# A change to a kernel

A Trainium2 kernel in raw Bass. Each change is traced through the code before it is run; then its result is given, and at the end why.

## The inputs

From the reference program:

~~~python
kernel_name = 'mk_xattn_ffn_d4_seqx_r8_7e9906'
~~~

The reference program's inputs, by name, type and shape:

~~~text
x: float32 [8, 128, 256]
ctx_2048: float32 [8, 128, 256]
L0_xattn_ln_w: float32 [256]
L0_xattn_ln_b: float32 [256]
L0_xattn_wq: float32 [2048, 256]
L0_xattn_wq_scale: float32 []
L0_xattn_q_in_scale: float32 [256]
L0_xattn_wqx: float32 [2048, 256]
L0_xattn_wqx_scale: float32 []
L0_xattn_qx_in_scale: float32 [256]
L0_xattn_wk: float32 [1024, 256]
L0_xattn_wk_scale: float32 []
L0_xattn_k_in_scale: float32 [256]
L0_xattn_wv: float32 [1024, 256]
L0_xattn_wv_scale: float32 []
L0_xattn_v_in_scale: float32 [256]
L0_xattn_w_kv_x: float32 [2048, 256]
L0_xattn_qln_w: float32 [128]
L0_xattn_qln_b: float32 [128]
L0_xattn_kln_w: float32 [128]
L0_xattn_kln_b: float32 [128]
L0_xattn_qxln_w: float32 [128]
L0_xattn_qxln_b: float32 [128]
L0_xattn_kxln_w: float32 [128]
L0_xattn_kxln_b: float32 [128]
L0_xattn_wproj: float32 [256, 4096]
L0_xattn_proj_w_scale: float32 []
L0_xattn_proj_in_scale: float32 []
L0_xattn_proj_smooth: float32 [4096]
L0_ffn_gate_weight: float32 [32, 256]
L0_ffn_gate_up_proj: float32 [32, 192, 256]
L0_ffn_down_proj: float32 [32, 256, 96]
L0_ffn_layer_alpha: float32 []
L1_xattn_q_w: float32 [256, 2048]
L1_xattn_q_b: float32 [2048]
L1_xattn_k_w: float32 [256, 2048]
L1_xattn_k_b: float32 [2048]
L1_xattn_v_w: float32 [256, 2048]
L1_xattn_v_b: float32 [2048]
L1_xattn_ki_w: float32 [256, 2048]
L1_xattn_ki_b: float32 [2048]
L1_xattn_vi_w: float32 [256, 2048]
L1_xattn_vi_b: float32 [2048]
L1_xattn_o_w: float32 [2048, 256]
L1_xattn_o_b: float32 [256]
L1_xattn_nq_s: float32 [2048]
L1_xattn_nkt_s: float32 [2048]
L1_xattn_nki_s: float32 [2048]
L1_ffn_Wr: float32 [256, 8]
L1_ffn_br: float32 [8]
L1_ffn_Wd: float32 [8, 256, 16]
L1_ffn_bd: float32 [8, 16]
L1_ffn_Wu: float32 [8, 16, 256]
L1_ffn_bu: float32 [8, 256]
L2_xattn_Wh: float32 [2, 128, 128]
L2_xattn_wg_w: float32 [256, 256]
L2_xattn_wo_w: float32 [256, 256]
L2_xattn_gn_gamma: float32 [256]
L2_xattn_gn_beta: float32 [256]
L2_ffn_w1: float32 [1024, 256]
L2_ffn_w2: float32 [256, 1024]
L3_xattn_Wq: float32 [256, 2048]
L3_xattn_Wk: float32 [256, 512]
L3_xattn_Wv: float32 [256, 512]
L3_xattn_Wo: float32 [2048, 256]
L3_xattn_q_norm_w: float32 [128]
L3_xattn_k_norm_w: float32 [128]
L3_ffn_gate_w: float32 [8, 256]
L3_ffn_w1: float32 [8, 256, 176]
L3_ffn_w2: float32 [8, 176, 256]
L3_ffn_w3: float32 [8, 256, 176]
L3_ffn_sw1: float32 [256, 176]
L3_ffn_sw2: float32 [176, 256]
L3_ffn_sw3: float32 [256, 176]
~~~

## The kernel

This version passes the check below. Parts that the changes do not touch are left out, as marked.

~~~python
from contextlib import ExitStack, contextmanager
import concourse.bass as bass
import numpy as np
from concourse import mybir
from concourse.alu_op_type import AluOpType as ALU
F32 = mybir.dt.float32
F32R = mybir.dt.float32r
BF16 = mybir.dt.bfloat16
U16 = mybir.dt.uint16
ACT = mybir.ActivationFunctionType
X = mybir.AxisListType.X
P = 128
TILES = 8
# ... lines 14 to 21 left out
ROUND_INT = 1.5 * 2.0 ** 23
EARLY, FIRST_UP = 2, 3
# ... lines 24 to 109 left out
def march(vts, steps, work):
    last = max(s for _, due in work for s in due)
    for g in range(vts * steps + last):
        for function, due in work:
            for k, s in enumerate(due):
                b, left = divmod(g - s, steps)
                if left == 0 and 0 <= b < vts:
                    function(b, k)
class Steady:
    def __init__(self, mem, name, per_tile, before=0):
        self.sem = mem.sem(name)
        self.per_tile, self.before = per_tile, before
# ... lines 122 to 126 left out
def layer0_attention(nc, top, res, w, before):
    PASSES, VTS = 2, 2 * TILES
    UNITS = [("k", 0), ("q", 0), ("k", 1), ("q", 1), ("v", 0), ("q", 2), ("v", 1), ("q", 3)]
    STEPS = len(UNITS)
    NORMED = [i for i, unit in enumerate(UNITS) if unit[0] != "v"]
    PLAIN = [i for i, unit in enumerate(UNITS) if unit[0] == "v"]
    QUERY = [i for i, unit in enumerate(UNITS) if unit[0] == "q"]
# ... lines 134 to 137 left out
    with phase_memory(nc, "l0a") as mem:
# ... lines 139 to 208 left out
        projected = Steady(mem, "l0a_projected", STEPS)
# ... lines 210 to 237 left out
        def bank_of(b, i):
            return proj_bank[(b * STEPS + i) % 3]
        at_norm, at_plain, at_query = NORMED, PLAIN, QUERY
        def later(due, n):
            return [s + n for s in due]
        LAST_X = TILES - 1
        F_TILE = VTS - 1
        F_ROWS_TILE, F_ROWS = VTS - 2, [8, 11, 12]
# ... lines 246 to 248 left out
        def in_tile(tile, function, due):
            def at_step(b, k):
                if b == tile:
                    function(k)
            return at_step, due
        EARLY = [(TILES, 1), (TILES, 2), (TILES + 1, 1), (TILES + 1, 2)]
        EARLY_TILE, EARLY_SCALE, EARLY_QUANT = 3, [5, 7, 23, 31], [6, 8, 24, 32]
# ... lines 256 to 290 left out
        def _(pe):
# ... lines 292 to 300 left out
            def project(b, i):
                kind, u = UNITS[i]
                core = b >= TILES
                G = b * STEPS + i
                if G >= 3:
                    pb, pi = divmod(G - 3, STEPS)
# ... lines 307 to 384 left out
            def first_up(k):
                if k == 0:
                    norm_done.wait(pe, norm_done.at(VTS - 1, NN))
                    values_done.wait(pe, values_done.at(VTS - 1, NV))
                    turned_out.wait(pe, turned_out.at(VTS - 1, NN))
# ... lines 390 to 398 left out
            march(VTS, STEPS, [(turn_probs, later(at_query, 7)), (score, later(at_query, 4)),
                               (mix, later(at_query, 8)), in_tile(F_TILE, turn_first, F_TURN),
                               in_tile(F_TILE, first_up, F_UP), (project_out, later(at_query, 11)),
                               (turn, later(at_norm, 3)), (project, range(STEPS))])
        @block.vector
        def _(v):
# ... lines 405 to 414 left out
            for i, (scale, weight) in enumerate((("qx", "wqx"), ("q", "wq"), ("k", "wk"), ("v", "wv"))):
                s = res.col(f"L0_xattn_{scale}_in_scale", 0, KC)
# ... lines 417 to 484 left out
            def quantise(b, i):
                b += 1
                if b == VTS or i >= quant_parts(b):
# ... lines 488 to 506 left out
            def row_max(b, a):
                scored.wait(v, scored.at(b, a + 1))
                v.tensor_reduce(neg_max[:, a, :], heads(score_bank), X, ALU.max, negate=True).then_inc(max_ready.sem, 1)
            def row_inverse(b, a):
# ... lines 511 to 552 left out
            march(VTS, STEPS, [(variance, later(at_norm, 1)), (row_inverse, later(at_query, 5)),
                               (row_max, later(at_query, 4)), (normalise, later(at_norm, 2)),
                               (add_to_x, [at_query[-1] + 11]), (swap_low, later(at_query, 3)),
                               (round_mixed, later(at_query, 8)), (prepare, range(STEPS)), (quantise, [4, 6, 8]),
                               in_tile(KV_TILE, centre_keys, KV_CENTRE), in_tile(KV_TILE, low_kv, KV_LOW),
                               in_tile(Q_TILE, centre_queries, Q_CENTRE),
                               in_tile(EARLY_TILE, quantise_early, EARLY_QUANT),
                               in_tile(F_ROWS_TILE, first_rows, F_ROWS)])
        @block.scalar
        def _(act):
# ... lines 563 to 566 left out
            for t in range(TILES):
                act.wait_ge(rows_turned, t + 1)
                for c in range(KC):
                    done = act.activation(ln_t[:, c, t * P:(t + 1) * P], proj_bank[t % 2][:, c * P:(c + 1) * P],
                                          ACT.Identity, scale=res.col("L0_xattn_ln_w", c), bias=res.col("L0_xattn_ln_b", c))
                done.then_inc(ln_ready, 1)
            act.wait_ge(scales_ready, 1)
            def high(n):
                kind, u, core = chunk_kind(n)
                cols = slice(u * BANK, (u + 1) * BANK)
                if kind == "v":
                    act.wait_ge(kv_loaded["v"], 32)
                    for c in range(KC):
                        done = act.activation(wv[0][:, c, cols], raw_kv["v"][:, c, cols], ACT.Copy,
                                              scale=in_scale[:, 3, c:c + 1])
# ... lines 582 to 594 left out
            def scale_part(b, i):
                core, t = divmod(b, TILES)
                for c in range(KC):
                    at = KC * (core + i) + c
                    done = act.activation(yq16[:, (KC * i + c) * P:(KC * i + c + 1) * P], ln_t[:, c, t * P:(t + 1) * P],
                                          ACT.Copy, scale=inv_in[:, at:at + 1])
                return done
            def scale_input(b, i):
                b += 1
                if b == VTS or i >= quant_parts(b):
# ... lines 605 to 609 left out
            def scale_early(k):
# ... lines 611 to 613 left out
            def square(b, n):
                projected.wait(act, projected.at(b, NORMED[n] + 1))
                var_ready.wait(act, b * NN + n)
                act.activation(squares[:, :, 0:P], heads(bank_of(b, NORMED[n])), ACT.Square, scale=float(P) ** -0.5)\
# ... lines 618 to 622 left out
            def keep_turned(b, n):
# ... lines 624 to 626 left out
                if kind == "q":
                    scored.wait(act, scored.at(b, u))
                    act.activation(q_t[:], turn_bank[:], ACT.Identity, scale=q_affine[:, core, 0:1],
                                   bias=q_affine[:, core, 1:2]).then_inc(turned_out.sem, 1)
                else:
                    scored.wait(act, scored.at(b - 1, 2 * u + 2))
                    name = "kln" if core else "kxln"
                    act.activation(k_t[:, u, :], turn_bank[:], ACT.Identity, scale=res.col(f"L0_xattn_{name}_w"),
                                   bias=res.col(f"L0_xattn_{name}_b")).then_inc(turned_out.sem, 1)
            def exponentials(b, a):
# ... lines 637 to 640 left out
                for h in range(HU):
                    done = act.activation(probs[:, a % 2, h * P:(h + 1) * P], score_bank[:, h * P:(h + 1) * P],
                                          ACT.Exp, bias=neg_max[:, a, h:h + 1], accum_out=row_sum[:, a, h:h + 1])
# ... lines 644 to 662 left out
            scale_input(-1, 0)
            high(0)
            def scale_probs(b, a):
                inv_ready.wait(act, inv_ready.at(b, a + 1))
                for h in range(HU):
                    pr = probs[:, a % 2, h * P:(h + 1) * P]
                    done = act.activation(pr, pr, ACT.Copy, scale=row_inv[:, a, h:h + 1])
                done.then_inc(probs_ready.sem, 1)
            def keep_first(k):
                act.wait_ge(f_turned, k + 1)
                act.wait_ge(p_low, 2 * NA)
# ... lines 674 to 684 stand in the diff
        @block.gpsimd
        def _(g):
            g.wait_ge(ready, 1)
            g.wait_ge(token_var_ready, 1)
            g.tensor_tensor(token_rstd[:], token_var[:], res.minus_half[:], ALU.pow).then_inc(token_rstd_ready, 1)
            def round_to(value, step, out, n, taken=None):
                g.drain()
                done = g.tensor_tensor(stepped[:, 0:n], value, step, ALU.add)
                if taken:
                    done.then_inc(taken, 1)
                g.drain()
                return g.tensor_tensor(out, stepped[:, 0:n], step, ALU.subtract)
            def quantise(b, i):
                b += 1
                if b == VTS or i >= quant_parts(b):
                    return
                quant_split.wait(g, quant_split.at(b, i + 1))
                projected.wait(g, projected.at(b - 2, STEPS))
# ... lines 703 to 735 left out
            march(VTS, STEPS, [(round_mixed, later(at_query, 9)), in_tile(F_ROWS_TILE, first_rstd, F_ROWS[0:1]), (rstd, later(at_norm, 1)),
                               in_tile(0, out_low_first, OUT_LOW), (quantise, [4, 6, 8]),
                               in_tile(EARLY_TILE, quantise_early, EARLY_QUANT),
                               in_tile(LAST_X, out_low_second, later(OUT_LOW, QUERY[0] + 11))])
class Gate:
    def __init__(self, mem, res, name, n, weights, norm, bank):
# ... lines 742 to 747 left out
        self.bias = None
# ... lines 749 to 762 left out
    def softmax(self, v, bias=None):
        v.wait_ge(self.logits_made, 1)
        logits = self.view()
        if bias is not None:
            row, number = bias
# ... lines 768 to 810 left out
def layer0_experts(nc, top, res, w, bias, before):
    E, NCH, INTER = 32, 24, 96
    HALVES, HALF = 2, 4 * P
    NF = HALVES * NCH
# ... lines 815 to 821 left out
    SHIFT, SHARE, MEMBERS, SCALED, FALLBACK, ACTIVE, SPLIT = ([min(s + 1, 6), s + 12] for s in range(7))
    TURN_WEIGHTS = [8, 19]
    PAIRS = [9, 10]
    NEXT_ROWS, NEXT = [NCH + LAG + 3, NCH + LAG + 4], [NCH + LAG + 5, NCH + LAG + 6]
    LATE = 4
    def once(steps, function):
        def at_step(b, _):
            if b in steps:
                function(steps.index(b))
        return at_step
    with phase_memory(nc, "l0f") as mem:
# ... lines 833 to 884 left out
        def _(pe):
# ... lines 886 to 950 left out
            march(NF, 1, [(once(LOGITS, gate_logits), [0]), (up_products, [0]), (once(TURN_WEIGHTS, turn_weights), [0]),
                          (once(PAIRS, turn_later), [0]), (down_products, [LAG + 1]),
                          (once(NEXT, turn_next), [0])])
            product_done.wait(pe, product_done.at(NF - 1, 1))
            pe.wait_ge(bias.ctx_loaded, 16)
            pe.wait_ge(res.loaded["l1_w_k"], 16)
            for u in range(EARLY_KEYS):
                key_products(pe, res, bias.ctx_pairs[:, 0, :, :], u, res.banks[u]).then_inc(bias.keys_made, 1)
        @block.scalar
        def _(act):
# ... lines 961 to 974 left out
            def exponentials(h):
# ... lines 976 to 1003 left out
            march(NF, 1, [(silu_of, [0]), (once(KEPT, keep_logits), [0]), (once(SHIFT, exponentials), [0]),
                          (once(TURN_WEIGHTS, keep_weights), [0]), (once(PAIRS, keep_later), [0]),
                          (spread_weights, [LAG - 2]), (once(NEXT, keep_next), [0])])
        @block.vector
        def _(v):
# ... lines 1009 to 1025 left out
            def shift_logits(h):
# ... lines 1027 to 1083 left out
            def finish_weights(h):
                if h > 0:
                    v.wait_ge(weight_turned, h)
                v.tensor_tensor(active[:], active[:], share[:], ALU.mult)
                v.drain()
                normalise(active[:], weight[:], 1e-12)
                v.engine_nop().then_inc(weight_ready, 1)
            def multiply(n, _):
# ... lines 1092 to 1116 left out
            march(NF, 1, [(weigh, [LAG]), (multiply, [0]), (once(SHIFT, shift_logits), [0]),
                          (once(ROWS, later_rows), [0]), (once(SHARE, share_probs), [0]),
                          (once(MEMBERS, find_members), [0]), (once(SCALED, find_active), [0]),
                          (once(FALLBACK, find_largest), [0]), (once(ACTIVE, add_fallback), [0]),
                          (once(SPLIT, finish_weights), [0]), (once([NCH - 1, NF - 1], add_to_x), [LAG + 1]),
                          (once(NEXT_ROWS, next_rows), [0])])
# ... lines 1123 to 1146 left out
def layer1_attention(nc, top, res, w, bias, before):
    EPS, PAIR = 1e-6, 2 * P
    PAIRS, GROUPS, NU, NA, HALF = TILES // 2, 4, 8, 8, 4 * P
    PERIODS = PAIRS + 1
    STEPS = 24
# ... lines 1152 to 1159 left out
    def later(due, n):
        return [s + n for s in due]
# ... lines 1162 to 1172 left out
    with phase_memory(nc, "l1a") as mem:
# ... lines 1174 to 1201 left out
        ctx_t = bias.ctx_pairs
# ... lines 1203 to 1245 left out
        def once(function):
            def in_first(p, k):
                if p == 0:
                    function(k)
            return in_first
# ... lines 1251 to 1299 left out
        def _(pe):
# ... lines 1301 to 1435 left out
            march(PERIODS, STEPS, [(score, SCORE), (mix, later(SCORE, 6)), (turn_probs, later(SCORE, 4)),
# ... lines 1437 to 1439 left out
                                   (project_out, later(SCORE, 7)), (project_l2_keys, L2_KEYS),
                                   (once(turn_late), LATE_TURN)])
        @block.vector
        def _(v):
# ... lines 1444 to 1447 left out
            v.wait_ge(bias.loaded, 32)
# ... lines 1449 to 1455 left out
            def keep_heads(kind, buf, p, u):
                if p == PAIRS:
                    return
                if ring_place(p, kind, u) < EARLY_KEYS:
                    v.wait_ge(bias.keys_made, u + 1)
# ... lines 1461 to 1469 left out
            def keep_queries(p, u):
                keep_heads("q", q_t, p, u)
            def keep_values(p, u):
# ... lines 1473 to 1479 left out
                v.tensor_tensor(v_slot(p, g, tt), ring_bank(p, "v", u)[:], bias.rows["v"][:, g * BANK:(g + 1) * BANK],
# ... lines 1481 to 1514 left out
            def row_max(period, j):
# ... lines 1516 to 1524 left out
            def row_inverse(p, j):
# ... lines 1526 to 1528 left out
            def steady_inverse(period, j):
                if 0 < period < PAIRS:
                    row_inverse(period - 1, j)
            def last_inverse(period, j):
                if period == PAIRS:
                    row_inverse(period - 1, j)
# ... lines 1535 to 1549 left out
            def add_to_x(period, _):
# ... lines 1551 to 1555 left out
                v.tensor_tensor(xt, xt, bias.rows["o"].unsqueeze(1).broadcast_to([P, 2, D]), ALU.add)
# ... lines 1557 to 1571 left out
            march(PERIODS, STEPS, [(row_max, SCORE), (steady_inverse, later(SCORE, 2)), (key_variance, later(KEY_SUM, 0)),
                                   (f_variance, [STEPS - 8]), (f_row, [STEPS - 6 + t for t in range(F_TILES)]),
                                   (make_diag, later(KEY_SUM, 2)), (query_variance, QUERY_SUM),
                                   (query_scale, later(QUERY_SUM, 2)), (keep_keys, KEYS), (keep_queries, QUERIES),
                                   (keep_values, VALUES), (normalise_keys, [20, 21, 22, 23]),
                                   (last_inverse, SCORE), (l3_variance, L3_KEYS), (keep_l3_keys, L3_TURNED),
                                   (normalise_l3_rows, later(L3_KEYS, 1)), (once(late_rows), LATE_ROWS),
                                   (add_to_x, [SCORE[-1] + 8])])
        @block.scalar
        def _(act):
# ... lines 1582 to 1607 left out
            def square_l3_keys(p, t):
                if p == PAIRS:
# ... lines 1610 to 1613 left out
                    act.activation(l3_squares[:, :, 0:P], heads(ring_bank(p, "k3", t)), ACT.Square, scale=SCALE).then_inc(l3_squared.sem, 1)
            def exponentials(period, j):
# ... lines 1616 to 1621 left out
                for h in range(HU):
                    done = act.activation(probs[:, j % 2, h * P:(h + 1) * P], score_bank[j % 2][:, h * P:(h + 1) * P],
                                          ACT.Exp, scale=q_scale[:, p % 2, tt:tt + 1], bias=exp_bias[:, j, h:h + 1],
# ... lines 1625 to 1646 left out
            march(PERIODS, STEPS, [(keep_mixed, later(SCORE, 6)), (exponentials, SCORE), (keep_probs, later(SCORE, 4)),
                                   (keep_l2_keys, L2_KEYS),
                                   (keep_spread, KEY_SPREAD), (square_keys, KEYS), (square_queries, QUERIES),
                                   (square_l3_keys, L3_KEYS), (once(keep_late), LATE_TURN)])
        @block.gpsimd
        def _(g):
# ... lines 1653 to 1684 left out
            def scale_probs(p, j):
# ... lines 1686 to 1688 left out
            def steady_scale(period, j):
                if 0 < period < PAIRS:
                    scale_probs(period - 1, j)
            def last_scale(period, j):
                if period == PAIRS:
                    scale_probs(period - 1, j)
# ... lines 1695 to 1699 left out
            march(PERIODS, STEPS, [(steady_scale, later(SCORE, 2)), (last_scale, SCORE), (f_token_rstd, [STEPS - 8]), (key_rstd, later(KEY_SUM, 1)),
                                   (query_rstd, later(QUERY_SUM, 1)), (add_keys, KEYS), (add_queries, QUERIES),
                                   (l3_key_rstd, L3_KEYS)])
def layer3(nc, top, res, w, out):
    EPS = 1e-6
    NA, STEPS = 4, 8
    UNIT = [0, 2, 4, 6]
# ... lines 1707 to 1711 left out
    NF = HALVES * NCH
    SIDE = P // 2
    FIRST_UP = TILES * STEPS - 1
    DOWN, DEEP = 7, 8
    VTS = (FIRST_UP + NF + DOWN) // STEPS + 1
    F_VAR = [(t + 2) * STEPS + 1 for t in range(TILES - 2)] + [65, 69]
    F_ROWS = [(t + 2) * STEPS + 3 for t in range(TILES - 2)] + [66, 70]
    F_TURN = [(t + 2) * STEPS + 4 for t in range(TILES - 2)] + [67, 71]
    LOGITS = [F_TURN[4], 72]
    SHIFT, SHARE, FIRST, SECOND, SPLIT = [53, 72], [54, 73], [55, 73], [56, 74], [57, 74]
    TURN_WEIGHTS = [SPLIT[0] + 1, 75]
# ... lines 1723 to 1725 left out
    def later(due, n):
        return [s + n for s in due]
    with phase_memory(nc, "l3a") as mem:
# ... lines 1729 to 1824 left out
        def chunk_at(b, k):
            n = b * STEPS + k - FIRST_UP
            return n if 0 <= n < NF else None
        def attention(function, made=0):
            def of_tile(b, k):
                if b < TILES and not (b == 0 and k < made):
                    function(b, k)
            return of_tile
        def once(steps, function):
            def at_step(b, k):
                if b * STEPS + k in steps:
                    function(steps.index(b * STEPS + k))
            return at_step
        every = range(STEPS)
# ... lines 1839 to 1864 left out
        def _(pe):
# ... lines 1866 to 2009 left out
            march(VTS, STEPS, [(attention(score, 2), later(UNIT, 2)), (attention(turn_probs, 1), later(UNIT, 4)),
                               (attention(turn, 2), later(UNIT, 1)), (attention(mix), later(UNIT, 5)),
                               (attention(project, NA), UNIT), (once(F_TURN, f_turn_rows), every),
                               (once(LOGITS, gate_logits), every), (once(TURN_WEIGHTS, turn_weights), every),
                               (attention(turn_rows), NORM), (attention(project_out), later(UNIT, 6)),
                               (up_products, every), (down_products, later(every, DOWN))])
# ... lines 2016 to 2022 left out
        def _(v):
# ... lines 2024 to 2043 left out
                                ALU.subtract, ALU.mult).then_inc(rows_ready.sem, 1)
            def keep_rows(b, a):
                projected.wait(v, projected.at(b, a + 1))
                turned.wait(v, turned.at(b, a - 1))
                squared.wait(v, squared.at(b, a - 1))
                v.tensor_copy(q_rows[:, a % 2, :], q_bank[a % 2][:]).then_inc(rows_kept.sem, 1)
            def variance(b, a):
                squared.wait(v, squared.at(b, a + 1))
                scale_ready.wait(v, scale_ready.at(b, a - 1))
                v.tensor_reduce(q_var[:, a % 2, :], squares[:], X, ALU.add).then_inc(var_ready.sem, 1)
            def keep_queries(b, a):
# ... lines 2055 to 2060 stand in the diff
                exp_done.wait(v, exp_done.at(b, a - 1))
                v.tensor_reduce(neg_max[:, a % 2, :], heads(score_bank[a % 2]), X, ALU.max, negate=True)
                v.drain()
                v.tensor_tensor(exp_bias[:, a % 2, :], neg_max[:, a % 2, :], q_scale[:, a, :], ALU.mult)\
                 .then_inc(bias_ready.sem, 1)
            def row_inverse(b, a):
                exp_done.wait(v, exp_done.at(b, a + 1))
                probs_ready.wait(v, probs_ready.at(b, a - 1))
                v.reciprocal(row_inv[:, a % 2, :], row_sum[:, a % 2, :]).then_inc(inv_ready.sem, 1)
            def add_to_x(b, _):
                projected_out.wait(v, projected_out.at(b, NA))
# ... lines 2072 to 2096 left out
            def shift_logits(h):
# ... lines 2098 to 2101 left out
            def share_gates(h):
                gate_exp_done.wait(v, gate_exp_done.at(h, 1))
                v.tensor_reduce(row[0][:], shares[:], X, ALU.add)
                v.drain()
                v.reciprocal(row[1][:], row[0][:])
                v.drain()
                v.tensor_tensor(shares[:], shares[:], along(row[1][:], E), ALU.mult)
                v.drain()
            def choose_first(h):
                first_largest(shares[:], first[:])
                v.scalar_tensor_tensor(rest[:], first[:], -2.0, shares[:], ALU.mult, ALU.add)
# ... lines 2113 to 2125 stand in the diff
                if n is None:
                    return
                r = rows_of(n % NCH)
                up_bank = up_banks[n % 2] if r.start == 0 else gate_banks[n % 2]
                silu_done.wait(v, silu_done.at(n, 1))
                v.tensor_tensor(product[r, n % 2, :], silu[r, n % 2, :], up_bank[r, :], ALU.mult)
                v.drain()
                v.wait_ge(spread_in[n % RING], spread_after(n))
                down_made.wait(v, down_made.at(n - DEEP, 1))
                v.tensor_tensor(hidden[n % DEEP][r, :], product[r, n % 2, :], spread[r, n % RING, :], ALU.mult)                 .then_inc(hidden_done.sem, 1)
            def last_add_to_x(k):
                tiles = LAST_TILES[k]
                v.wait_ge(last_down_made, k + 1)
                xt = res.x[:, 4 + tiles[0]:5 + tiles[-1], :].rearrange("p a n -> p (a n)")
                first = (tiles[0] % 2) * D
                v.tensor_tensor(xt, xt, down_banks[tiles[0] // 2][:, first:first + len(tiles) * D], ALU.add)\
                 .then_inc(last_x_done, 1)
            def f_add_to_x(h):
                down_made.wait(v, down_made.at((h + 1) * NCH - 1, 1))
# ... lines 2145 to 2161 stand in the diff
        @block.scalar
        def _(act):
            def keep_xn(b, _):
                t = b + 1
                if t == TILES:
                    return
                rows_turned.wait(act, rows_turned.at(t, 1))
                projected.wait(act, projected.at(t - 1, 0))
                act.activation(xn_t[:, t % 2, :, :], turn_bank[:, 0:D].rearrange("p (c n) -> p c n", c=KC), ACT.Copy)\
                   .then_inc(xn_ready.sem, 1)
# ... lines 2172 to 2175 left out
            def exponentials(b, a):
# ... lines 2177 to 2179 left out
                for h in range(HU):
                    done = act.activation(probs[:, a % 2, h * P:(h + 1) * P], score_bank[a % 2][:, h * P:(h + 1) * P],
                                          ACT.Exp, scale=q_scale[:, a, h:h + 1], bias=exp_bias[:, a % 2, h:h + 1],
# ... lines 2183 to 2214 left out
            march(VTS, STEPS, [(attention(keep_probs), later(UNIT, 4)), (attention(exponentials), later(UNIT, 2)),
                               (attention(square, 2), UNIT), (once(LOGITS, keep_logits), every),
                               (once(TURN_WEIGHTS, keep_weights), every), (once(F_TURN, keep_f_xn), every),
                               (attention(keep_xn), NORM), (attention(keep_mixed), later(UNIT, 5)),
                               (once(SHIFT, gate_exponentials), every), (silu_of, every)])
        @block.gpsimd
        def _(g):
# ... lines 2222 to 2235 left out
            def scale_probs(b, a):
# ... lines 2237 to 2244 left out
            march(VTS, STEPS, [(attention(scale_probs), later(UNIT, 2)), (attention(query_scale), UNIT),
                               (attention(token_rstd_of), [2]), (once(F_VAR, f_token_rstd), every)])
class TernaryWeights:
# ... lines 2248 to 2279 left out
    def round(self, eng, scratch, i):
        eng.tensor_scalar(scratch, self.flat[i], self.inv_rms[:, i:i + 1], ROUND_INT, ALU.mult, ALU.add)
        eng.drain()
        eng.tensor_scalar(scratch, scratch, ROUND_INT, 1.0, ALU.subtract, ALU.min)
# ... lines 2284 to 2286 left out
def layer1_adapters_to_layer2(nc, top, res, w, ternary, loads, late_loads):
    E, ANNEALED = 8, 3.0 * (1.0 - 1 / 625)
    GN_EPS = 0.001
    T_EPS, F = 1e-5, 1024
    Q_EPS = 1e-6
    FC = F // P
    HALVES, HALF, PAIRS, WIDE = 2, 4 * P, TILES // 2, 2 * P
    NEXT_MOMENTS, NEXT_ROWS, NEXT_XN, NEXT_KEEP = 3, 4, 5, 7
    NEXT_TURN, NEXT_PROJECT, NEXT_QUERIES = 6, [7, 11], 9
    with phase_memory(nc, "mid") as mem:
# ... lines 2297 to 2314 left out
        moments = mem.sb("moments", [TILES, 2])
        var = mem.sb("var", [TILES])
        rstd = mem.sb("rstd", [TILES])
        neg_mean = mem.sb("neg_mean", [TILES])
        offset = mem.sb("offset", [TILES])
        in_rows = view(res.wa, 16384, TILES, D)
        in_var = mem.sb("in_var", [TILES])
        in_rstd = mem.sb("in_rstd", [TILES])
        in_max = mem.sb("in_max", [TILES])
        in_inv = mem.sb("in_inv", [TILES])
        in_scale = mem.sb("in_scale", [TILES])
# ... lines 2326 to 2332 stand in the diff
        magic = mem.sb("magic", [1])
        act_rows = [view(res.wa, start, F) for start in (22528, 23552, 10240, 11264)]
        act_max = mem.sb("act_max", [TILES])
        in_step = mem.sb("in_step", [TILES])
        act_step = mem.sb("act_step", [TILES])
        act_inv = mem.sb("act_inv", [TILES])
        act_scale = mem.sb("act_scale", [TILES])
        act_q = mem.sb("act_q", [2, F], BF16)
        act_t = mem.sb("act_t", [2, F], BF16)
        next_var = mem.sb("next_var", [1])
        next_rstd = mem.sb("next_rstd", [1])
# ... lines 2344 to 2381 left out
        x_done = mem.sem("mid_x_done")
# ... lines 2383 to 2395 left out
        act_inv_ready = mem.sem("mid_act_inv_ready")
        act_scaled = mem.sem("mid_act_scaled")
# ... lines 2398 to 2410 left out
        l3_values_made = mem.sem("mid_l3_values_made")
        l3_values_kept = mem.sem("mid_l3_values_kept")
# ... lines 2413 to 2430 left out
        def _(sp):
# ... lines 2432 to 2439 left out
            sp.wait_ge(l3_values_made, TILES)
# ... lines 2441 to 2444 left out
        def _(pe):
# ... lines 2446 to 2486 left out
            def project_l3_values(t):
# ... lines 2488 to 2504 left out
                mm.then_inc(l3_values_made, 1)
# ... lines 2506 to 2602 left out
            def turn_in(p):
                pe.wait_ge(in_q_ready, p + 1)
                if p == 0:
                    pe.wait_ge(shifted, 3)
                else:
                    pe.wait_ge(in_t_ready, p)
                for i in range(2):
                    for c in range(KC):
                        at = (i * KC + c) * P
                        mm = pe.transpose(in_bank[:, :].bitcast(BF16)[:, at:at + P], in_q[:, p % 2, i, c * P:(c + 1) * P],
                                          res.ident16[:])
                mm.then_inc(in_turned, 1)
# ... lines 2615 to 2717 left out
            project_l3_values(3)
            project_l3_values(4)
            turn_in(0)
            project_out(3)
            wide(0)
            wide(1)
            project_l3_values(5)
            turn_in(1)
            for t in range(2, TILES + 4):
                if t < TILES:
# ... lines 2728 to 2736 stand in the diff
                    turn_act(t - 3)
                if t >= 4:
                    narrow(t - 4)
                if t in NEXT_PROJECT:
                    project_next(NEXT_PROJECT.index(t))
                if t == NEXT_QUERIES:
                    turn_next_queries()
        @block.scalar
        def _(act):
            def pair_home(out, p):
# ... lines 2747 to 2750 left out
            def keep_values(n):
                h, half = value_parts[n]
                act.wait_ge(values_made, n + 1)
                act.activation(values[:, h, half * HALF:(half + 1) * HALF], up_banks[n % 2][:], ACT.Copy).then_inc(values_kept, 1)
            gate.scalar(act)
            for h in range(HALVES):
                act.wait_ge(down_made, h + 1)
                act.activation(relu[:, h, :], wide_banks[h][:], ACT.Relu, bias=res.col("L1_ffn_bd")).then_inc(relu_done, 1)
            for h in range(HALVES):
                act.wait_ge(weight_turned, h + 1)
# ... lines 2761 to 2767 stand in the diff
            def keep_rows(p):
                act.wait_ge(rows_turned, p + 1)
                act.activation(pair_home(xn_t, p), pair_view(pair_banks[p % 2]), ACT.Copy).then_inc(xn_ready, 1)
            def keep_queries(p):
                act.wait_ge(q_made, p + 1)
                act.activation(q_t[:, :, p * WIDE:(p + 1) * WIDE],
                               wide_banks[p % 2][:, :].rearrange("p (h n) -> p h n", h=2), ACT.Copy).then_inc(q_kept, 1)
            def keep_gates(p):
                act.wait_ge(gate_made, p + 1)
                act.activation(gates_t[:, :, p * WIDE:(p + 1) * WIDE],
                               small_bank[:, :].rearrange("p (c n) -> p c n", c=KC), ACT.Relu).then_inc(gate_kept, 1)
            def norm_mix(p):
                act.wait_ge(rstd_ready, p + 1)
                for i in range(2):
                    t = 2 * p + i
                    done = act.activation(mixed[:, t, :], mix_banks[p][:, i * D:(i + 1) * D], ACT.Identity,
                                          bias=offset[:, t:t + 1], scale=rstd[:, t:t + 1])
                done.then_inc(mix_normed, 1)
            def shift(p):
# ... lines 2787 to 2789 left out
                for c in range(KC):
                    done = act.activation(gated_t[:, p % 2, c, :], turn_banks[p % 2][:, c * WIDE:(c + 1) * WIDE], ACT.Identity,
                                          bias=res.col("L2_xattn_gn_beta", c), scale=res.col("L2_xattn_gn_gamma", c))
                done.then_inc(shifted, 1)
            def keep_in(p):
                act.wait_ge(in_turned, p + 1)
                if p >= 2:
                    act.wait_ge(wide_made, 2 * p - 2)
                act.activation(in_t[:, p % 2, :, :].rearrange("p i n -> p (i n)"), in_bank[:, :].bitcast(BF16)[:, 0:2 * D],
                               ACT.Copy).then_inc(in_t_ready, 1)
            def gelu(t):
# ... lines 2801 to 2804 left out
                for n in range(2):
                    done = act.activation(act_rows[t % 4][:, n * BANK:(n + 1) * BANK], mix_banks[2 * (t % 2) + n][:], ACT.Gelu,
                                          scale=in_scale[:, t:t + 1])
                done.then_inc(gelu_done, 1)
            def normalise_in(p):
                act.wait_ge(in_rstd_ready, p + 1)
                for t in (2 * p, 2 * p + 1):
                    done = act.activation(in_rows[:, t, :], res.x[:, t, :], ACT.Identity, bias=in_offset[:, t:t + 1],
                                          scale=in_rstd[:, t:t + 1])
                done.then_inc(in_normed, 1)
            def scale_in(p):
                act.wait_ge(in_inv_ready, p + 1)
                if p >= 1:
                    act.wait_ge(in_q_ready, p)
                for t in (2 * p, 2 * p + 1):
# ... lines 2820 to 2829 stand in the diff
                    act.wait_ge(narrow_made, t - 1)
                act.activation(act_t[:, t % 2, :], act_bank[:, :].bitcast(BF16), ACT.Copy).then_inc(act_t_ready, 1)
            keep_rows(0)
            keep_queries(0)
            keep_gates(0)
            keep_rows(1)
            keep_rows(2)
            keep_queries(1)
            keep_gates(1)
            keep_rows(3)
            keep_values(0)
            keep_queries(2)
            keep_gates(2)
            keep_queries(3)
# ... lines 2844 to 2847 left out
            act.activation(spare[:], res.minus_half[:, 0:1], ACT.Gelu)
            norm_mix(0)
            for p in range(PAIRS):
                if p + 1 < PAIRS:
                    norm_mix(p + 1)
                shift(p)
            normalise_in(0)
            scale_in(0)
            keep_l3_values(3)
            normalise_in(1)
            keep_l3_values(4)
# ... lines 2859 to 2879 stand in the diff
            act.activation(magic[:], magic[:], ACT.Exp, scale=0.0)
        @block.vector
        def _(v):
            def row_pair(out, scale, p):
                for t in (2 * p, 2 * p + 1):
                    done = v.tensor_scalar(out[:, t, :], res.x[:, t, :], res.moments[:, t, 0:1], scale[:, t:t + 1],
                                           ALU.subtract, ALU.mult)
                return done
            def add_pair(p):
                v.wait_ge(up_made, p + 1)
                xt = res.x[:, 2 * p:2 * p + 2, :].rearrange("p a n -> p (a n)")
# ... lines 2891 to 2902 left out
            gate.softmax(v, bias=(route_bias[:], ANNEALED))
# ... lines 2904 to 2945 left out
            def add_to_x(p):
# ... lines 2947 to 2951 left out
                if p < ACT_PAIRS:
                    v.tensor_scalar(in_neg[:, pair], res.moments[:, pair, 0], -1.0, None, ALU.mult)
                v.tensor_scalar(in_var[:, pair], res.moments[:, pair, 1], T_EPS, None, ALU.add).then_inc(in_var_ready, 1)
            def step_in(p):
                pair = slice(2 * p, 2 * p + 2)
                if p < ACT_PAIRS:
                    v.wait_ge(in_normed, p + 1)
                else:
                    v.wait_ge(in_rstd_ready, p + 1)
                    row_pair(in_rows, in_rstd, p)
                    v.drain()
                v.tensor_reduce(in_max[:, pair], in_rows[:, pair, :], X, ALU.max, apply_absolute_value=True)
                v.drain()
                v.tensor_scalar(in_step[:, pair], in_max[:, pair], T_EPS, 1.0 / 127.0, ALU.max, ALU.mult)
                v.drain()
                v.reciprocal(in_inv[:, pair], in_step[:, pair]).then_inc(in_inv_ready, 1)
            def round_in(p):
                if p < ACT_PAIRS:
                    v.wait_ge(in_rounded, p + 1)
                else:
                    v.drain()
                    for t in (2 * p, 2 * p + 1):
                        v.tensor_scalar(in_round[:, t % 2, :], in_rows[:, t, :], in_inv[:, t:t + 1], ROUND_INT, ALU.mult, ALU.add)
                    v.drain()
                if p >= 2:
                    v.wait_ge(in_turned, p - 1)
                v.tensor_scalar(in_q[:, p % 2, :, :], in_round[:], ROUND_INT, 127.0, ALU.subtract, ALU.min).then_inc(in_q_ready, 1)
            def scale_of_act(t):
                v.wait_ge(gelu_done, t + 1)
                a = act_rows[t % 4]
# ... lines 2982 to 2985 left out
                v.reciprocal(act_inv[:, t:t + 1], act_step[:, t:t + 1]).then_inc(act_inv_ready, 1)
            def finish_act(t):
                a = act_rows[t % 4]
                v.wait_ge(act_scaled, t + 1)
                if t >= 2:
                    v.wait_ge(act_turned, t - 1)
                v.tensor_scalar(act_q[:, t % 2, :], a, ROUND_INT, 127.0, ALU.subtract, ALU.min).then_inc(act_q_ready, 1)
# ... lines 2993 to 3011 left out
            def copy_l3_values(t):
                v.wait_ge(l3_values_made, t + 1)
# ... lines 3014 to 3018 left out
            open_gate(0)
            open_gate(1)
            copy_l3_values(2)
            add_to_x(0)
            open_gate(2)
            add_to_x(1)
            step_in(0)
            open_gate(3)
            round_in(0)
            step_in(1)
# ... lines 3029 to 3042 stand in the diff
                    keep_next_xn()
                if t == NEXT_KEEP:
                    keep_next_rows()
                if t >= 3:
                    add_narrow(t - 3)
                if t == NEXT_MOMENTS:
                    next_moments()
        @block.gpsimd
        def _(g):
            g.wait_ge(f_var_ready, 1)
            g.tensor_tensor(f_rstd[:, LAST], f_var[:, LAST], res.minus_half[:, LAST], ALU.pow).then_inc(f_rstd_ready, 1)
            g.memset(magic[:], ROUND_INT)
# ... lines 3055 to 3069 left out
            def in_rstd_of(p):
                pair = slice(2 * p, 2 * p + 2)
                g.wait_ge(in_var_ready, p + 1)
                done = g.tensor_tensor(in_rstd[:, pair], in_var[:, pair], res.minus_half[:, pair], ALU.pow)
                if p < ACT_PAIRS:
                    g.drain()
                    done = g.tensor_tensor(in_offset[:, pair], in_neg[:, pair], in_rstd[:, pair], ALU.mult)
                done.then_inc(in_rstd_ready, 1)
            def in_scale_of(p):
                g.wait_ge(in_inv_ready, p + 1)
                for t in (2 * p, 2 * p + 1):
                    done = g.tensor_tensor(in_scale[:, t:t + 1], in_step[:, t:t + 1], ternary.rms[:, 0:1], ALU.mult)
                done.then_inc(in_scale_ready, 1)
            def act_scale_of(t):
# ... lines 3084 to 3099 stand in the diff
PLACES = {
    "l0_e_gate": ("b", 0, (KC, 3072)), "l0_route": ("b", 6144, (KC, 32)),
    "l0_e_up": ("a", 0, (KC, 3072)), "l0_e_down": ("a", 6144, (24, D)),
    "l1_w_q": ("a", 12288, (KC, 2048)), "l1_w_k": ("a", 16384, (KC, 2048)), "l1_w_v": ("a", 20480, (KC, 2048)),
    "l1_w_o": ("b", 0, (16, D)),
    "l1_f_down": ("b", 4096, (KC, P)), "l1_f_up": ("b", 4352, (1, D)), "l1_route": ("b", 4608, (KC, 8)),
    "l2_heads": ("b", 4624, (2, P)), "l2_gate": ("a", 256, (KC, D)), "l2_out": ("a", 768, (KC, D)),
    "l2_ctx_t": ("a", 1280, (KC, 1024)), "l2_decay": ("a", 3328, (2, P)),
    "l2_w1": ("a", 4096, (KC, 1024)), "l2_w2": ("a", 6144, (8, D)),
    "l3_w_k": ("a", 16384, (KC, 512)), "l3_w_v": ("a", 21504, (KC, 512)),
    "l3_w_q": ("a", 0, (KC, 2048)), "l3_w_o": ("a", 4096, (16, D)),
# ... lines 3111 to 3121 left out
def build(nc, w, out, phases):
    with ExitStack() as ctx:
# ... lines 3124 to 3138 left out
        with ExitStack() as two_phases:
            bias = BiasRows(Memory(nc, two_phases))
            def early_loads(sp):
                loader(res, w, "l0_e_down", "l1_w_q", "l1_w_k", "l1_w_v")(sp)
                bias.load(sp, w)
            if phases >= 2:
                layer0_experts(nc, top, res, w, bias, early_loads)
            if phases >= 3:
                layer1_attention(nc, top, res, w, bias,
# ... lines 3148 to 3237 left out
~~~

## The check

Each version is built for the chip and then run in the instruction-level simulator with its race detector on. The run must end, and the outputs must be finite and agree with the reference within bounds. A version can fail by a data race, a semaphore race, a deadlock, NaN or inf, wrong values, a read of memory that it has not written, or a refusal by the build. The simulator fills memory that was never written with NaN and refuses most reads of bytes that still belong to an earlier tile.

## Change 1, to the kernel above

~~~diff
--- before.py
+++ after.py
@@ -674,11 +674,11 @@
                 act.activation(res.first_xn_t[:, :, 2 * k * P:2 * (k + 1) * P].rearrange("p c (i n) -> p i c n", i=2),
                                f_banks[k][:, :].rearrange("p (i c n) -> p i c n", i=2, c=KC), ACT.Copy)\
                    .then_inc(f_xn_ready, 1)
-            march(VTS, STEPS, [(exponentials, later(at_query, 5)), (scale_probs, later(at_query, 6)),
+            march(VTS, STEPS, [(exponentials, later(at_query, 5)), (scale_probs, later(at_query, 6)), (scale_input, [1, 3, 7]),
                                (keep_values, later(at_plain, 1)), (keep_turned, later(at_norm, 3)),
                                (prepare, range(STEPS)), (keep_probs, later(at_query, 7)), (square, at_norm),
                                in_tile(KV_TILE, high_kv, KV_HIGH),
-                               (scale_input, [1, 3, 7]), in_tile(EARLY_TILE, scale_early, EARLY_SCALE),
+                               in_tile(EARLY_TILE, scale_early, EARLY_SCALE),
                                (swap_high, later(at_query, 2)), (swap_out_high, later(at_query, 11)),
                                in_tile(F_TILE, keep_first, F_TURN)])
             act.activation(q_t[:, 0:1], q_t[:, 0:1], ACT.Silu)
@@ -2055,6 +2055,12 @@
                 turned.wait(v, turned.at(b, a + 1))
                 scored.wait(v, scored.at(b, a - 1))
                 v.tensor_copy(q_t[:, a % 2, :], turn_bank[:]).then_inc(q_kept.sem, 1)
+            def first_queries(b, a):
+                if b == 0:
+                    keep_queries(b, a)
+            def later_queries(b, a):
+                if b > 0:
+                    keep_queries(b, a)
             def row_max(b, a):
                 scored.wait(v, scored.at(b, a + 1))
                 scale_ready.wait(v, scale_ready.at(b, a + 1))
@@ -2113,13 +2119,13 @@
                 v.drain()
             def choose_second(h):
                 first_largest(rest[:], second[:])
+            def make_weights(h):
                 v.tensor_tensor(first[:], first[:], second[:], ALU.add)
                 v.drain()
                 weight_turned.wait(v, weight_turned.at(h, 0))
                 v.tensor_tensor(weight[:, :, 0:E], first[:], shares[:], ALU.mult)
                 v.memset(weight[:, :, E:E + 1], 1.0)
                 v.drain()
-            def finish_weights(h):
                 v.engine_nop().then_inc(weight_ready.sem, 1)
             def multiply(b, k):
                 n = chunk_at(b, k)
@@ -2145,17 +2151,19 @@
                 for k in range(2):
                     xt = res.x[:, 4 * h + 2 * k:4 * h + 2 * k + 2, :].rearrange("p a n -> p (a n)")
                     v.tensor_tensor(xt, xt, down_banks[k][:], ALU.add).then_inc(f_x_done.sem, 1)
+            keep_queries(0, 0)
             variance(0, 0)
-            keep_queries(0, 0)
             keep_rows(0, 1)
-            march(VTS, STEPS, [(attention(row_max), later(UNIT, 2)), (attention(keep_queries, 1), later(UNIT, 1)),
-                               (attention(keep_rows, 2), UNIT), (attention(row_inverse), later(UNIT, 2)),
+            march(VTS, STEPS, [(attention(row_max), later(UNIT, 2)), (attention(later_queries), later(UNIT, 1)),
+                               (once(SHIFT, shift_logits), every), (once(SHARE, share_gates), every),
+                               (once(FIRST, choose_first), every), (once(SECOND, choose_second), every),
+                               (once(SPLIT, make_weights), every),
+                               (attention(keep_rows, 2), UNIT), (attention(first_queries, 1), UNIT),
+                               (attention(row_inverse), later(UNIT, 2)),
                                (attention(variance, 1), UNIT), (attention(token_variance), [1]),
                                (attention(token_rows), [3]), (attention(add_to_x), [UNIT[-1] + 7]),
                                (once(F_VAR, f_variance), every), (once(F_ROWS, f_token_rows), every),
-                               (once(SHIFT, shift_logits), every), (once(SHARE, share_gates), every),
-                               (once(FIRST, choose_first), every), (once(SECOND, choose_second), every),
-                               (once(SPLIT, finish_weights), every), (multiply, later(every, 1)),
+                               (multiply, later(every, 1)),
                                (once(ADD, f_add_to_x), every)])
             for k in range(len(LAST_TILES)):
                 last_add_to_x(k)
@@ -2326,7 +2334,7 @@
         in_neg = mem.sb("in_neg", [TILES])
         in_offset = mem.sb("in_offset", [TILES])
         spare = mem.sb("spare", [1])
-        ACT_PAIRS = 2
+        ACT_PAIRS = TILES // 2
         in_round = mem.sb("in_round", [2, D])
         in_q = mem.sb("in_q", [2, 2, D], BF16)
         in_t = mem.sb("in_t", [2, 2, D], BF16)
@@ -2728,9 +2736,10 @@
                     wide(t)
                 if t == 3:
                     project_l3_values(6)
+                    turn_in(2)
                     project_l3_values(7)
-                if t % 2 == 1 and t // 2 + 1 < PAIRS:
-                    turn_in(t // 2 + 1)
+                if t == 4:
+                    turn_in(3)
                 if t == NEXT_TURN:
                     turn_next()
                 if 3 <= t < TILES + 3:
@@ -2761,7 +2770,7 @@
                 act.wait_ge(cleared, 1)
                 act.activation(weight_t[0:E, h, :], pair_banks[h][0:E, :], ACT.Copy).then_inc(weight_t_ready, 1)
             def keep_l3_values(t):
-                act.wait_ge(l3_values_made, TILES if t >= 6 else t + 1)
+                act.wait_ge(l3_values_made, t + 1)
                 act.activation(res.l3_values[:, t, :], l3_value_banks[t][:], ACT.Copy).then_inc(l3_values_kept, 1)
             keep_l3_values(0)
             ternary.sum_squares(act, squares)
@@ -2820,10 +2829,6 @@
                     done = act.activation(in_round[:, t % 2, :], in_rows[:, t, :], ACT.Identity, bias=magic[:],
                                           scale=in_inv[:, t:t + 1])
                 done.then_inc(in_rounded, 1)
-            def scale_act(t):
-                act.wait_ge(act_inv_ready, t + 1)
-                act.activation(act_rows[t % 4], act_rows[t % 4], ACT.Identity, bias=magic[:],
-                               scale=act_inv[:, t:t + 1]).then_inc(act_scaled, 1)
             def keep_act(t):
                 act.wait_ge(act_turned, t + 1)
                 if t >= 2:
@@ -2859,21 +2864,26 @@
             scale_in(1)
             keep_in(0)
             gelu(0)
+            normalise_in(2)
             keep_in(1)
             gelu(1)
             keep_l3_values(5)
+            scale_in(2)
             for t in range(TILES + 1):
-                if t < TILES:
-                    scale_act(t)
                 if 2 <= t + 2 < TILES:
                     gelu(t + 2)
                 if t == 0:
                     keep_l3_values(6)
+                    normalise_in(3)
+                if t == 1:
+                    keep_in(2)
                     keep_l3_values(7)
                 if t >= 1:
                     keep_act(t - 1)
-                if t % 2 == 1 and (t + 3) // 2 < PAIRS:
-                    keep_in((t + 3) // 2)
+                if t == 1:
+                    scale_in(3)
+                if t == 2:
+                    keep_in(3)
             act.wait_ge(next_rows_kept, 1)
             act.wait_ge(squares_cleared, 1)
             act.activation(res.l3_squares[:, :, 0:P], heads(res.l3_q_rows[:, 0, :]), ACT.Square)
@@ -3029,14 +3039,17 @@
             add_to_x(2)
             round_in(1)
             add_to_x(3)
+            step_in(2)
             for t in range(TILES + 3):
                 if t < TILES:
                     scale_of_act(t)
                 if 1 <= t <= TILES:
                     finish_act(t - 1)
-                if t % 2 == 0 and t // 2 + 2 < PAIRS:
-                    step_in(t // 2 + 2)
-                    round_in(t // 2 + 2)
+                if t == 0:
+                    round_in(2)
+                    step_in(3)
+                if t == 1:
+                    round_in(3)
                 if t == NEXT_ROWS:
                     normalise_next()
                 if t == NEXT_XN:
@@ -3084,16 +3097,22 @@
                 g.wait_ge(act_inv_ready, t + 1)
                 g.tensor_tensor(act_scale[:, t:t + 1], act_step[:, t:t + 1], ternary.rms[:, 1:2], ALU.mult)\
                  .then_inc(act_scale_ready, 1)
+            def scale_act(t):
+                g.wait_ge(act_inv_ready, t + 1)
+                g.tensor_scalar(act_rows[t % 4], act_rows[t % 4], act_inv[:, t:t + 1], ROUND_INT, ALU.mult, ALU.add)\
+                 .then_inc(act_scaled, 1)
             in_rstd_of(0)
             in_rstd_of(1)
             in_scale_of(0)
             in_rstd_of(2)
             in_scale_of(1)
             in_rstd_of(3)
+            in_scale_of(2)
             for t in range(TILES):
+                scale_act(t)
                 act_scale_of(t)
-                if t % 2 == 0 and t // 2 + 2 < PAIRS:
-                    in_scale_of(t // 2 + 2)
+                if t == 0:
+                    in_scale_of(3)
                 if t == NEXT_MOMENTS:
                     g.wait_ge(next_var_ready, 1)
                     g.tensor_tensor(next_rstd[:], next_var[:], res.minus_half[:, 0:1], ALU.pow).then_inc(next_rstd_ready, 1)
~~~

### Trace

1. Hunks in order.
- Layer 0 ACT march: `(scale_input, [1, 3, 7])` moves from after `high_kv` to after `scale_probs` (`yq16`, `inv_in`, `ln_t`).
- Layer 3 DVE: `first_queries` and `later_queries` split `keep_queries` (`q_t`, `turn_bank`, `q_kept`).
- Layer 3 DVE: the tail of `choose_second` joins `make_weights` (`first`, `second`, `weight`, `weight_ready`).
- Layer 3 DVE prelude: `keep_queries(0, 0)` moves before `variance(0, 0)`. In the march, gate work moves up and `first_queries` runs at `UNIT`.
- Mid: `ACT_PAIRS` goes from 2 to 4 (`in_neg`, `in_offset`, `in_rows`, `in_round`).
- Mid PE: `turn_in(2)` goes between value products 6 and 7; `turn_in(3)` goes to t=4.
- Mid ACT: `keep_l3_values` waits for t+1; `scale_act` goes; pairs 2 and 3 are normalised and scaled here.
- Mid DVE: `step_in(2)` precedes the loop; `round_in(2)`, `step_in(3)` and `round_in(3)` are at t=0, 0, 1.
- Mid Pool: `scale_act` arrives; `in_scale_of(2)` and `in_scale_of(3)` move up.

2. Layer 0. Does `scale_input` now wait on something ACT does later in the same step? For i=0,1,2 it runs at steps 1, 3, 7 for tile b+1. Its consumers run at 4, 6, 8 on DVE and Pool. The previous tile's third part is quantised at global step 8(b-1)+8 = 8b, ahead of ACT's next third part at 8b+7. The relative order with `scale_early` (steps 7 and 23 coincide with part 2) stays: `scale_input` first. Its own wait lines (605-609) are left out. The printed due steps put its producers in earlier steps, so the shift within the step shows no cycle.

3. Layer 3 coverage of `keep_queries`. The prelude does (0,0). `attention(first_queries, 1)` does (0,1), (0,2), (0,3) at g=2, 4, 6. `later_queries` is empty for b=0 and does (1,0) at g=9. Each unit is copied once, in order, so `q_kept` counts as before.

4. Does the earlier first tile deadlock? At g=2 DVE issues `row_max(0,0)`, then `first_queries(0,1)`, which needs `turned` at 2. PE marks `turn` as made 2, so `turn(0,1)` is before its march and needs `keep_rows(0,1)`, done in DVE's prelude. At g=4, `keep_rows(0,2)` precedes `first_queries(0,2)` in the list, which waits for PE `turn(0,2)` at step 5. That turn needs those rows, and `q_kept` through (0,1) is already given.

PE's march has no `score` or `turn_probs` for tile 0 before step 6. Its pre-march `turn_probs(0,0)` needs `row_inverse(0,0)`, which DVE reaches at g=2 after `first_queries(0,1)`. That closes if PE turns unit 1 before it turns probabilities 0. The PE prelude is left out, so this order is not shown.

At g=6 `keep_rows(0,3)` precedes `first_queries(0,3)`, which waits for PE step 7. PE step 6 holds `score(0,2)` (needs `q_kept` 3, given at g=4) and `turn_probs(0,1)` (its inverse was at DVE g=4). At step 7 `turn` is listed before `mix`. No cycle there. The `q_t` slot for a=3 is guarded by `scored.at(b, a - 1)`.

5. The prelude swap. `keep_queries(0,0)` takes the turn of rows held since the middle phase; its wait line names `turned`, and that of `variance(0,0)` names `squared`. Neither printed wait is fed by the other operation, so the swap closes.

6. Gate weights. h=0: `choose_second` at 56, `make_weights` at 57. h=1: both at 74, and the list keeps SECOND before SPLIT. `first`, `second` and `shares` are not rewritten between 56 and 57. `first_largest` was already followed directly by a reader of its output in `choose_first` and here. `make_weights` drains before `engine_nop().then_inc(weight_ready.sem, 1)`.

Can the move ahead of `multiply` block? At 72 `shift_logits(1)` needs PE's logits at 72, listed ahead of `up_products`, and ACT's `keep_logits`, listed ahead of `silu_of`. At 73 `share_gates(1)` needs ACT `gate_exponentials` at 72, which waits only for the shift. `multiply(9)` follows it. At 54, the ACT exponentials of 53 depend on DVE work up to 53. All close.

7. Middle phase, start. ACT: `normalise_in(0)`, `scale_in(0)`, ..., `scale_in(1)`, `keep_in(0)`, `gelu(0)`, `normalise_in(2)`, `keep_in(1)`, `gelu(1)`, `keep_l3_values(5)`, `scale_in(2)`. `normalise_in(2)` needs `in_rstd_ready` 3, from Pool after DVE `add_to_x(2)`. DVE's `step_in(2)` waits `in_normed` 3, behind `gelu(0)` on ACT, hence behind `wide(0)`, `keep_in(0)`, `turn_in(0)`, `round_in(0)`. All precede it on DVE. `scale_in(2)` waits `in_inv_ready` 3 and `in_q_ready` 2 (`round_in(1)`), so `in_round` is free.

8. DVE t=0: `round_in(2)` needs `in_rounded` 3, available. `step_in(3)` needs `normalise_in(3)`, after `gelu(2)` and `keep_l3_values(6)`. PE reaches `wide(2)`, `wide(3)` and product 6 with `gelu(0)`, `gelu(1)` and `keep_in(1)` done. Product 6 precedes `turn_in(2)`; no later DVE work is needed.

DVE t=1: `finish_act(0)` issues before `round_in(3)`. ACT's `scale_in(3)` is behind `gelu(3)`, `keep_in(2)`, value 7 and `keep_act(0)`. That last needs `turn_act(0)`, which needs `act_q_ready` 1 from `finish_act(0)`. PE gets there after `turn_in(2)` (`in_q_ready` 3) and product 7. Closed.

9. t=2 on ACT: `gelu(4)` needs `wide(4)`, fed by `keep_in(2)`. `keep_act(1)` needs `turn_act(1)`, behind `turn_in(3)`. That needs `round_in(3)` at DVE t=1 and `in_t_ready` 3. Then `keep_in(3)` needs `wide_made` 4. `wide(6)` comes two trips later. No cycle.

10. Pool. `in_scale_of(2)` needs `step_in(2)` before DVE's loop. `scale_act(0)` needs `act_inv_ready` 1; `in_scale_of(3)` needs `step_in(3)` at DVE t=0. At t=3 `scale_act(3)` precedes the `next_var_ready` wait, so `finish_act(3)` is not held. Operands are SBUF fp32 with one `[P, 1]` scalar and an immediate, so the PSUM prohibition in the Trainium skill's GPSIMD page is not touched. The intermediate rounding of the product differs from the fused activation only at rounding ties or nearby.

11. Is `act_rows` still ordered once ACT no longer rescales it? `gelu(4)` overwrites slot 0. ACT earlier passed `keep_act(0)`, which waits `act_turned` 1, after `finish_act(0)`, after Pool's `act_scaled` 1. The same holds for `gelu(5)` after `keep_act(1)`. The write is ordered.

12. `ACT_PAIRS = 4`: `in_neg` and `in_offset` have `[TILES]` columns. `in_neg` is written under `p < ACT_PAIRS` ahead of the `in_var_ready` increment, and Pool drains before `in_offset`. `in_rows` for tiles 4 to 7 is written by ACT before `in_normed`.

13. `keep_l3_values(6)` now reads while product 7 may run. Is that a bank conflict? `l3_w_v` makes a value 512 fp32 wide, a whole 2 KiB bank. The old order made 6 and 7 before either was kept, so they occupy different banks. `turn_in` writes `in_bank`, guarded by `in_t_ready`. The increments come from PE alone, in order, so t+1 is exact.

14. Weighing: no printed line gives a cycle, unordered access or illegal operand. The riskiest new access is Pool's in-place write of `act_rows`, closed by `v.wait_ge(act_scaled, t + 1)` and `act.wait_ge(act_turned, t + 1)`. The remaining doubt is the unseen PE prelude of layer 3. The forecast is a pass.

Verdict before the run: it passes the check (chance of passing: 83 in 100).

### Result

The version failed with a data race.

~~~text
RaceCondition: Single-core race (core 0)
WRITE(all_weights_a) without proper synchronization with prior op READ(all_weights_a) which is PE instruction #3578, but this WRITE is only synchronized with PE instructions through #3573.
Prior Instruction I-12772 :  PE Matmult wait:S[mid_x_done]>=4 out=[dt.float32@bank4_set:[[512, 128], [1, 512]]] in=[dt.float32@all_weights_a_set+21504:[[24576, 128], [1, 512]], dt.float32@all_weights_a_set+2176:[[24576, 128], [1, 128]]] start_tensor_calc=True stop_tensor_calc=False tile_size=(128, 128) tile_position=(0, 0) 
Current Instruction I-13116 : ACT Activation wait:S[mid_l3_values_made]>=7 out=[dt.float32@all_weights_a_set+21504:[[24576, 128], [1, 512]]] in=[dt.float32@bank7_set:[[512, 128], [1, 512]], 0, 1, 0] func=ActivationFunctionType.Copy  update:S[mid_l3_values_kept]++1
~~~

## Trying a fix

The waiting side is ACT's `keep_l3_values(6)`: it writes 512 columns of `all_weights_a` from 21504 after `mid_l3_values_made` reaches 7. PE #3578 reads the same 512 columns there, and ACT is synchronized with PE only through #3573. `PLACES` puts `l3_w_v` at 21504 with `(KC, 512)`, so the read is of value weights and tile 6's home overwrites their first half. That read belongs to product 7, which comes after product 6 on PE. The removed condition `TILES if t >= 6 else t + 1` held tile 6 until product 7 had ended. Step 13 checked PSUM banks, not the SBUF destination. A repair must order this write after the last weight read, and restoring that wait does so. Tile 7 already waits for 8; tiles 0 to 5, at 512 columns each, likely end below 21504.

~~~diff
--- before.py
+++ after.py
@@ -2771,5 +2771,5 @@
                 act.activation(weight_t[0:E, h, :], pair_banks[h][0:E, :], ACT.Copy).then_inc(weight_t_ready, 1)
             def keep_l3_values(t):
-                act.wait_ge(l3_values_made, t + 1)
+                act.wait_ge(l3_values_made, TILES if t >= 6 else t + 1)
                 act.activation(res.l3_values[:, t, :], l3_value_banks[t][:], ACT.Copy).then_inc(l3_values_kept, 1)
             keep_l3_values(0)
~~~

A count of 8 covers product 7's reads. The new risk is a cycle, as `turn_in(2)` now stands before product 7. It needs `round_in(2)`, which needs `scale_in(2)`, issued by ACT before `keep_l3_values(6)`; DVE issues `round_in(2)` before `step_in(3)`, which waits for ACT's later `normalise_in(3)`. `keep_in(1)` is earlier too. So the wait closes. Layer 3's unseen PE prelude, not reached by the message, remains the main doubt. Chance of passing: 83 in 100.

The patched version passed the check.

The run confirms that restoring the wait removes the race and that `turn_in(2)` ahead of product 7 closes no cycle; the patched version was not run on a chip. It cures the fault. It takes back that one hunk: tile 6's copy no longer overlaps product 7, and `normalise_in(3)` queues behind it. Calling the copy after `normalise_in(3)` with the same wait would avoid that queue. The end address of tiles 0 to 5 stays a guess.

## Why change 1 failed

The rule comes from the message and the code: a write must be ordered after every earlier read of its bytes, and across engines that takes a wait or a chain of waits. A count of 7 proves products 0 to 6 finished, not product 7. Before the change a count of 8 protected both late tiles. A chip could go wrong too: the Trainium skill's architecture page calls unsynchronised access by parallel engines a real hazard. Product 7 could multiply by tile 6's values.

The trace in hindsight. Step 13 went wrong: "The increments come from PE alone, in order, so t+1 is exact." It asked only about PSUM banks, chiefly whether those of products 6 and 7 differ. They do, but the copy's destination, `res.l3_values[:, t, :]`, was never traced. A count exact for one product was taken as enough for the write.

The address of `res.l3_values` is left out, yet two printed clues pointed at it. The removed `TILES if t >= 6` singled out exactly two tiles of 512 columns, and `l3_w_v` is `(KC, 512)`. The line `sp.wait_ge(l3_values_made, TILES)` is another wait for all eight products.

Step 14 therefore ranked the wrong access as riskiest and denied any unordered access in error. Its remaining doubt, the unseen PE prelude of layer 3, closed: the patched version passed.

Two smaller slips did not decide the run. Step 6 asked about a move ahead of `multiply`, but the gate work already stood ahead of it; what it passed is `keep_rows` through `f_token_rows`. Step 2 left out that step 31 of `scale_early` is also due with part 2 (24 + 31 = 55 = 6 × 8 + 7); the order there is unchanged too.

To carry over. When a change weakens a wait ahead of a write, such as a copy out of PSUM, check what earlier reads of the destination that wait covered, as well as the source. A stronger wait on only the last slots may protect operands that later matmuls still read there.
